# A change to a kernel

A Trainium2 kernel in Tile for eight cores. Each change is traced through the code before it is run; then its result is given, and at the end why.

## The inputs

From the reference program:

~~~python
kernel_name = 'mk_seq_postln_d2_jaxref_r8_9d0209'
~~~

The reference program's inputs, by name, type and shape, before any split over the cores:

~~~text
L0_attn_input: bfloat16 [8, 512, 128]
L0_attn_qkv: bfloat16 [128, 3, 16, 64]
L0_attn_q_bias: bfloat16 [16, 64]
L0_attn_positional: bfloat16 [32, 16, 64]
L0_attn_out_kernel: bfloat16 [1024, 128]
L0_attn_out_bias: bfloat16 [128]
L0_ffn_Wg: bfloat16 [128, 8]
L0_ffn_bg: bfloat16 [8]
L0_ffn_W1: bfloat16 [8, 128, 256]
L0_ffn_b1: bfloat16 [8, 256]
L0_ffn_W2: bfloat16 [8, 256, 128]
L0_ffn_b2: bfloat16 [8, 128]
L1_attn_wq: bfloat16 [128, 128]
L1_attn_bq: bfloat16 [128]
L1_attn_wk: bfloat16 [128, 128]
L1_attn_bk: bfloat16 [128]
L1_attn_wv: bfloat16 [128, 128]
L1_attn_bv: bfloat16 [128]
L1_attn_wo: bfloat16 [128, 128]
L1_attn_bo: bfloat16 [128]
L1_attn_wfq: bfloat16 [128, 128]
L1_attn_bfq: bfloat16 [128]
L1_attn_wfg: bfloat16 [128, 128]
L1_attn_bfg: bfloat16 [128]
L1_attn_up: bfloat16 [16, 1, 8]
L1_attn_uz: bfloat16 [16, 1, 8]
L1_ffn_gate_w: bfloat16 [128, 8]
L1_ffn_w1: bfloat16 [8, 128, 512]
L1_ffn_w2: bfloat16 [8, 512, 128]
~~~

## The kernel

This version passes the check below. Parts that the changes do not touch are left out, as marked.

~~~python
import ml_dtypes
import numpy as np
from concourse import bass, mybir
F32 = mybir.dt.float32
BF = mybir.dt.bfloat16
AF = mybir.ActivationFunctionType
ALU = mybir.AluOpType
AX = mybir.AxisListType
S_W = (3.0 * 128 * 16 * 64) ** (-0.25)
S_O = S_W * (1024 * 128) ** (-0.25)
EPS = 1e-5
CORES = ("core_a", "core_b", "hbm")
def input_shard_spec():
    return {"L0_attn_input": (CORES, None, None)}
def _const_tables():
    s, f = 512, 16
    i = np.arange(f, dtype=np.float64)
    w = 1250.0 ** (-(2 * i) / 32.0)
    t = np.arange(s, dtype=np.float64)
    ang = w[:, None] * t[None, :]
    sn, cs = np.sin(ang), np.cos(ang)
    amp = np.sqrt(2.0) * 32.0 ** (-0.5) / S_W
# ... lines 23 to 31 left out
    one = np.ones_like(u)
    kc = np.zeros((128, s))
    for g in range(4):
        for r, row in enumerate([-2 * u2h, 4 * u, -2 * one, -2 * u2h, 4 * u, -2 * one, -2 * u2l]):
            kc[32 * g + 8 + r] = row
    ident = np.eye(128)
    tri = np.triu(np.ones((128, 128)))
    tris = np.triu(np.ones((128, 128)), 1)
# ... lines 40 to 45 left out
    sel = sel.reshape(128, 1024)
    parts = [("ident", ident), ("tqe", tqe), ("tqo", tqo), ("tri", -tri), ("m16", m16), ("kc", kc), ("sel", sel), ("tris", -tris)]
    off, cols, o = {}, [], 0
    for name, a in parts:
        off[name] = (o, a.shape[1])
        cols.append(a)
        o += a.shape[1]
    return np.concatenate(cols, 1).astype(ml_dtypes.bfloat16), off, kt.astype(ml_dtypes.bfloat16)
def kernel(tc, ins, outs, stage=None):
    nc = tc.nc
    out = outs[0]
    V, A, G, T, SP = nc.vector, nc.scalar, nc.gpsimd, nc.tensor, nc.sync
    MAN = {mybir.EngineType.PE, mybir.EngineType.Activation, mybir.EngineType.DVE}
# ... lines 59 to 66 left out
    zero_d = nc.inline_tensor(np.zeros((128, 512), ml_dtypes.bfloat16), name="zeros")
    lt_d = nc.inline_tensor(np.array([[-1.0 if r < c else 0.0 for r in range(8)] for c in range(8)], np.float32), name="lt")
    cst = tc.sbuf_pool(name="cst", bufs=1)
    with cst as C, tc.sbuf_pool(name="wk", bufs=2) as W, tc.psum_pool(name="ps", bufs=2) as PS:
        made = {}
        def ct(shape, dt, name):
            if name not in made:
                made[name] = C.tile(shape, dt, name=name, tag=name)
            return made[name]
        def misc(shape, dt=F32):
            return PS.tile(shape, dt, name="m", tag="m", bufs=4)
# ... lines 78 to 99 left out
        def kt_fill(p0, p1, eng):
            for two in range(2):
                lo = 64 * (1 - two)
                eng.dma_start(out=kk4[lo:lo + 64, p0:p1, two, :], in_=kt_d[:, :].unsqueeze(1).to_broadcast([64, p1 - p0, 512]))
# ... lines 104 to 108 left out
        for k, nm in enumerate(("bq", "bk", "bv")):
            G.dma_start(out=vrow5[k:k + 1, :], in_=ins["L1_attn_" + nm][:].unsqueeze(0))
        for k, nm in enumerate(("up", "uz")):
            G.dma_start(out=vrow5[3 + k:4 + k, :], in_=ins["L1_attn_" + nm][:, :, :].rearrange("n o d -> o (n d)"))
        SP.dma_start(out=tabs[:, 1152:], in_=tab_d[:, 1152:])
# ... lines 114 to 156 left out
        def late_loads(after):
            for dst in (kkz[0:1, 0, 0:1], f1[0:1, 0, 0:1], f2[0:1, 0, 0, 0:1]):
                G.tensor_copy(dst, after)
            SP.dma_start(out=kkz[:], in_=zero_d[:, :].unsqueeze(1).to_broadcast([128, 16, 512]))
            SP.dma_start(out=f1[:], in_=ins["L1_ffn_w1"][:, :, :].rearrange("e d f -> d e f"))
            SP.dma_start(out=f2[:], in_=ins["L1_ffn_w2"][:, :, :].rearrange("e (f u) d -> f e u d", u=4))
        def tb(name, rows=128):
            o, n = off[name]
            return tabs[0:rows, o:o + n]
        ident, tri, tris = tb("ident"), tb("tri"), tb("tris")
        sel = tb("sel").rearrange("x (e c) -> x e c", e=8)
        tqs = (tb("tqe"), tb("tqo"))
        ppbd = ct([128, 8, 128], BF, "ppbd")
        V.memset(ppbd[:], 0.0)
# ... lines 171 to 189 left out
        def wq_transposes(hf):
            ps = misc([128, 4, 128], BF)
            for p in range(4):
                T.transpose(ps[:, p, :], wq[:, (4 * hf + p) * 128:(4 * hf + p + 1) * 128], ident)
            V.tensor_copy(wqT[:, 4 * hf:4 * hf + 4, :], ps[:])
        def wq_copies(hf):
            for two, a in ((0, 0), (1, 3)):
                d, x = wqr[:, 4 * hf:4 * hf + 4, a, :], wq3[:, 4 * hf:4 * hf + 4, two, :]
                if hf:
                    G.tensor_copy(d, x)
                else:
                    A.activation(d, x, AF.Copy)
        def wq_fold(p0, p1):
            ps = misc([128, p1 - p0, 128])
            for p in range(p0, p1):
                T.matmul(ps[:, p - p0, :], lhsT=wqT[:, p, :], rhs=ppbd[:, p, :], start=True, stop=True)
            V.tensor_copy(wqr[:, p0:p1, 1:3, :].rearrange("x p a h -> x p (a h)"), ps[:])
        def start():
            wm = misc([128, 128])
            def warm0(n):
                for _ in range(n):
                    T.matmul(wm[:], lhsT=onesb[:, 0:128], rhs=onesb[:, 0:128], start=True, stop=True)
# ... lines 212 to 223 left out
            for i in range(4):
                T.transpose(xh[i // 2][:, i % 2, :], x_sb[:, i, :], ident)
            A.activation(xT[:, 0:256], xh[0][:].rearrange("x i t -> x (i t)"), AF.Copy)
            V.tensor_copy(xT[:, 256:512], xh[1][:].rearrange("x i t -> x (i t)"))
# ... lines 228 to 230 left out
        def start_bias():
            ps = misc([128, 8])
            for p in range(8):
                T.matmul(ps[64:128, p:p + 1], lhsT=ppbd[:, p, 0:64], rhs=vcb[:, p:p + 1], start=True, stop=True)
                T.matmul(ps[0:64, p:p + 1], lhsT=ppbd[:, p, 64:128], rhs=vcb[:, p:p + 1], start=True, stop=True)
            V.tensor_scalar(bqr[64:128, :, 0], ps[64:128, :], 1.0 / S_W, None, ALU.mult)
            V.tensor_scalar(bqr[0:64, :, 1], ps[0:64, :], 1.0 / S_W, None, ALU.mult)
            V.tensor_scalar(bqr[0:64, :, 0], vcb[0:64, :], 1.0 / S_W, None, ALU.mult)
            V.tensor_scalar(bqr[64:128, :, 1], vcb[64:128, :], 1.0 / S_W, None, ALU.mult)
# ... lines 240 to 243 left out
        def vproj(half, j):
            ps = misc([128, 512])
            T.matmul(ps[:], lhsT=xT[:, j * 128:(j + 1) * 128], rhs=wv[:, half * 512:(half + 1) * 512], start=True, stop=True)
            A.activation(vx[j][:, half * 8:half * 8 + 8, 0:64], ps[:].rearrange("t (n h) -> t n h", h=64), AF.Copy)
        def qproj(n, h, mid=None):
            p, two, c = n // 2, n % 2, slice(256 * h, 256 * h + 256)
            ps = misc([128, 256])
            T.matmul(ps[:], lhsT=wqr[:, p, 2 * two:2 * two + 2, :].rearrange("x a h -> x (a h)"), rhs=xT[:, c], start=True, stop=True)
            if mid:
                mid()
            V.scalar_tensor_tensor(qr[:, n, c], ps[:], bqr[:, p, two:two + 1], tqs[two][:, c], ALU.add, ALU.mult)
        def kproj(p):
# ... lines 256 to 262 left out
            ks = W.tile([128, 512], BF, name="ks", tag="ks", bufs=2)
            A.activation(ks[:, lo:512], ps[:], AF.Copy)
            G.tensor_copy(kk[64:128, 2 * p + 1, :], ks[64:128, :])
            lo = 256 if p == 0 else 0
            V.tensor_copy(kk[0:64, 2 * p, lo:512], ks[0:64, lo:512])
        def score(dst, n, j, q0, q1):
            T.matmul(dst, lhsT=kk[:, n, j * 128:(j + 1) * 128], rhs=qr[:, n, q0:q1], start=True, stop=True)
        def causal(ap_list, pattern):
            G.affine_select(ap_list, ap_list, pattern=pattern, compare_op=ALU.is_ge, fill=0.0, base=0, channel_multiplier=-1)
        SC = S_W / 8.0
        units = [(0, n) for n in range(16)] + [(2, n) for n in range(16)] + [(3, n) for n in range(16)]
        def s0(u, P0):
            i, n = u
            s = P0.tile([128, 512], F32, name="S0", tag="S0", bufs=2)
            if i == 0:
                score(s[:, 0:256], n, 0, 0, 256)
                score(s[:, 256:384], n, 1, 128, 256)
            else:
                for j in range(i + 1):
                    score(s[:, j * 128:(j + 1) * 128], n, j, i * 128, (i + 1) * 128)
            return s
        def exp0(u, s):
            i, n = u
            w = 512 if i == 3 else 384
            pt = W.tile([128, 512], BF, name=("pta", "", "ptb", "ptc")[i], tag="pt", bufs=6)
            A.activation(pt[:, 0:w], s[:, 0:w], AF.Exp, scale=SC)
            if i == 0:
                causal(pt[:, 0:384].rearrange("k (c b) -> k c b", b=128)[:, 0:3:2, :], [[0, 2], [1, 128]])
            else:
                causal(pt[:, i * 128:(i + 1) * 128], [[1, 128]])
            return pt
        def pv0(u, pt, st, P0):
            i, n = u
            if i == 0:
                if n % 2 == 0:
                    st["o"] = P0.tile([128, 2, 2, 65], F32, name="o0", tag="o0", bufs=2)
# ... lines 299 to 306 left out
            else:
                if n % 4 == 0:
                    st["o"] = P0.tile([128, 4, 65], F32, name="o0", tag="o0", bufs=2)
# ... lines 310 to 312 left out
                if n % 4 == 3:
                    V.reciprocal(rl[:, i, n - 3:n + 1], o[:, :, 64])
                    V.tensor_tensor(osb[:, i, n - 3:n + 1, :], o[:, :, 0:64],
                                    rl[:, i, n - 3:n + 1].unsqueeze(2).to_broadcast([128, 4, 64]), ALU.mult)
        bg = []
        def advance():
            for g in list(bg):
                if next(g, "end") == "end":
                    bg.remove(g)
        def unsafe(rs, shape):
            b0 = ct(shape, F32, "x2o_2")
            b1_ = ct(shape, F32, "x2o_3")
            bad = ct([128, 1], F32, "uns2")
            badb = ct([128, 1], BF, "uns3")
            V.tensor_scalar(b0[:], rs, 1e-25, None, ALU.is_lt)
            V.scalar_tensor_tensor(b1_[:], rs, 1e20, b0[:], ALU.is_gt, ALU.add, accum_out=bad[:])
            V.tensor_copy(badb[:], bad[:])
            return badb
        def rows(s, scale, vs, d, dst):
            mx = W.tile([128, 1], F32, name="mx", tag="mx", bufs=2)
            V.tensor_reduce(mx[:], s, AX.X, ALU.max)
            V.tensor_scalar(mx[:], mx[:], -scale, None, ALU.mult)
            pr = W.tile([128, 512], BF, name="pr", tag="pt", bufs=6)
            A.activation(pr[:], s, AF.Exp, scale=scale, bias=mx[:])
            ps = misc([128, 4, 128], BF)
            for j in range(4):
                T.transpose(ps[:, j, :], pr[:, j * 128:(j + 1) * 128], ident)
            pt = W.tile([128, 4, 128], BF, name="prT", tag="pt", bufs=6)
            V.tensor_copy(pt[:], ps[:])
# ... lines 342 to 344 left out
            lr = W.tile([128, 1], F32, name="lr", tag="lr", bufs=2)
            V.reciprocal(lr[:], o[:, d:d + 1])
            V.tensor_scalar(dst, o[:, 0:d], lr[:], None, ALU.mult)
        K = {}
        def prep():
# ... lines 350 to 368 left out
            ps = misc([128, 128], BF)
            T.transpose(ps[:], w1s["wq"][:], ident)
            V.tensor_copy(lqT[:], ps[:])
            yield
# ... lines 373 to 398 left out
            for k in range(2):
                G.tensor_scalar(upz[:, k, :], tb("m16"), vcol[:, 11 + k:12 + k], -2.0, ALU.mult, ALU.mult)
                G.tensor_scalar(up1[:, k, :], tb("m16"), vcol[:, 11 + k:12 + k], None, ALU.mult)
            yield
            bqk = ct([128, 8], F32, "bqk")
# ... lines 404 to 417 left out
            for a in range(4):
                V.tensor_scalar(kcb[:, a, :], tb("kc"), bqk[:, 4 + a:5 + a], None, ALU.add)
                yield
        def stats(pre, mv):
            st = W.tile([128, 6], F32, name="st", tag="st", bufs=4)
            V.bn_stats(st[:], pre)
            V.bn_aggr(mv, st[:])
        def rstd(rs, var):
            A.activation(rs, var, AF.Ln, bias=epsc[:])
            A.activation(rs, rs, AF.Exp, scale=-0.5)
# ... lines 428 to 435 left out
        def to_rows(i):
            SP.dma_start(out=x3[32 * i:32 * i + 32, :, :], in_=x2[:, i, :])
        def post0(tl, act, pad=True):
            nt, N, c0, tag = len(tl), 128 * len(tl), 128 * tl[0], f"_{tl[0]}"
            mv = ct([128, nt, 2], F32, "mv" + tag)
            rs = ct([128, nt], F32, "rs" + tag)
            for k, i in enumerate(tl):
                ot = W.tile([128, 8, 128], BF, name="ot", tag="ot", bufs=2)
                ps = misc([128, 8, 128], BF)
                for c in range(8):
                    T.transpose(ps[:, c, :], osb[:, i, 2 * c:2 * c + 2, :].rearrange("t n h -> t (n h)"), ident)
                yield
                if act(k):
                    A.activation(ot[:], ps[:], AF.Copy)
                else:
                    V.tensor_copy(ot[:], ps[:])
                yield
                ps = misc([128, 128])
                for c in range(8):
                    T.matmul(ps[:], lhsT=ot[:, c, :], rhs=wo0[:, c, :], start=c == 0, stop=c == 7)
                yield
                V.scalar_tensor_tensor(x1[:, i, :], ps[:], S_O, K["xb"][:, i, :], ALU.mult, ALU.add)
                stats(x1[:, i, :], mv[:, k, :])
            yield
            rstd(rs[:], mv[:, :, 1])
            yield
            for k, i in enumerate(tl):
                V.tensor_scalar(x1[:, i, :], x1[:, i, :], mv[:, k, 0:1], rs[:, k:k + 1], ALU.subtract, ALU.mult)
            yield
            xt16 = ct([128, N], BF, "xt16" + tag)
            xtl = ct([128, N], BF, "xtl" + tag)
            ps = misc([128, N])
            for k, i in enumerate(tl):
                T.transpose(ps[:, k * 128:(k + 1) * 128], x1[:, i, :], id32[:])
            yield
            A.activation(xt16[:], ps[:], AF.Copy)
            V.tensor_tensor(xtl[:], ps[:], xt16[:], ALU.subtract)
            yield
            def up(e0):
                hh = W.tile([128, 2, 2, N], BF, name="h", tag="h1" if tl[0] == 3 else f"hm{nt}", bufs=4 if tl[0] == 3 else 3)
                if nt == 2:
                    for e in (e0, e0 + 1):
                        ph = misc([128, 2, N])
                        for u in range(2):
                            T.matmul(ph[:, u, :], lhsT=w1[:, e, bass.ds(u, 128, step=2)], rhs=xt16[:], start=True, stop=True)
                        for u in range(2):
                            if act(e):
                                A.activation(hh[:, e - e0, u, :], ph[:, u, :], AF.Relu, bias=K["b1T"][:, u, e:e + 1])
                            else:
                                V.tensor_scalar(hh[:, e - e0, u, :], ph[:, u, :], K["b1T"][:, u, e:e + 1], 0.0, ALU.add, ALU.max)
                else:
                    ph = misc([128, 2, 2, N])
                    for e in (e0, e0 + 1):
                        for u in range(2):
                            T.matmul(ph[:, e - e0, u, :], lhsT=b1[:, bass.ds(u, 128, step=2)], rhs=sel[:, e, 0:N], start=True, stop=False)
                            T.matmul(ph[:, e - e0, u, :], lhsT=w1[:, e, bass.ds(u, 128, step=2)], rhs=xt16[:], start=False, stop=True)
                    if act(e0 // 2):
                        A.activation(hh[:], ph[:], AF.Relu)
                    else:
                        V.tensor_scalar(hh[:], ph[:], 0.0, None, ALU.max)
                return hh
            lg = misc([128, nt, 8])
            for k in range(nt):
                T.matmul(lg[:, k, :], lhsT=xt16[:, k * 128:(k + 1) * 128], rhs=wgb[:], start=True, stop=False)
                T.matmul(lg[:, k, :], lhsT=xtl[:, k * 128:(k + 1) * 128], rhs=wgb[:], start=False, stop=True)
            hs = {0: up(0)}
            lt = ct([128, nt, 8], F32, "lt" + tag)
            V.tensor_tensor(lt[:], lg[:], K["bgB"][:].unsqueeze(1).to_broadcast([128, nt, 8]), ALU.add)
            m8 = ct([128, nt, 8], F32, "m8" + tag)
            for k in range(nt):
                V.max(m8[:, k, :], lt[:, k, :])
            ee = ct([128, nt, 8], F32, "ee" + tag)
            V.tensor_tensor(ee[:], lt[:], m8[:, :, 0:1].to_broadcast([128, nt, 8]), ALU.subtract)
            yield
            A.activation(ee[:], ee[:], AF.Exp)
            hs[2] = up(2)
            yield
            cu = ct([128, nt, 8], F32, "cu" + tag)
            den = ct([128, nt], F32, "den" + tag)
            for k in range(nt):
                V.scalar_tensor_tensor(cu[:, k, :], lt[:, k, :], m8[:, k, 1:2], ee[:, k, :], ALU.is_ge, ALU.mult, accum_out=den[:, k:k + 1])
            V.reciprocal(den[:], den[:])
            V.tensor_tensor(cu[:], cu[:], den[:].unsqueeze(2).to_broadcast([128, nt, 8]), ALU.mult)
            def combine(e0, y):
                for e in (e0, e0 + 1):
                    for k, i in enumerate(tl):
                        if nt == 1 and e % 2 == 1:
                            if e == 1:
                                V.tensor_scalar(x2o[:], y[:, k, e - e0, :], cu[:, k, e:e + 1], None, ALU.mult)
                            else:
                                V.scalar_tensor_tensor(x2o[:], y[:, k, e - e0, :], cu[:, k, e:e + 1], x2o[:], ALU.mult, ALU.add)
                        else:
                            V.scalar_tensor_tensor(x2[:, i, :], y[:, k, e - e0, :], cu[:, k, e:e + 1],
                                                   (x1 if e == 0 else x2)[:, i, :], ALU.mult, ALU.add)
                if nt == 1 and e0 == 6:
                    V.tensor_tensor(x2[:, tl[0], :], x2[:, tl[0], :], x2o[:], ALU.add)
            x2o = ct([128, 128], F32, "x2o" + tag) if nt == 1 else None
            y = None
            if nt == 1:
                hs[4] = up(4)
                yield
            for e0 in range(0, 8, 2):
                y0, y = y, misc([128, nt, 2, 128])
                for e in (e0, e0 + 1):
                    for k in range(nt):
                        T.matmul(y[:, k, e - e0, :], lhsT=sel[:, e, :], rhs=b2[:], start=True, stop=False)
                        for u in range(2):
                            T.matmul(y[:, k, e - e0, :], lhsT=hs[e0][:, e - e0, u, k * 128:(k + 1) * 128], rhs=w2[:, e, u, :],
                                     start=False, stop=u == 1)
                if nt == 1 and e0 == 0:
                    hs[6] = up(6)
                if e0 > 0:
                    combine(e0 - 2, y0)
                if tl[0] == 3 and e0 == 4:
                    pc = c_early()
                if tl[0] == 3 and e0 == 6:
                    warm(WM[0])
                yield
                if e0 + 4 < 8 and nt == 2:
                    hs[e0 + 4] = up(e0 + 4)
                    yield
            combine(6, y)
            for k, i in enumerate(tl):
                stats(x2[:, i, :], mv[:, k, :])
            yield
            rstd(rs[:], mv[:, :, 1])
            yield
            for k, i in enumerate(tl):
                V.tensor_scalar(x2b[:, i, :], x2[:, i, :], mv[:, k, 0:1], rs[:, k:k + 1], ALU.subtract, ALU.mult)
            yield
            ps = misc([128, N], BF)
            for k, i in enumerate(tl):
                T.transpose(ps[:, k * 128:(k + 1) * 128], x2b[:, i, :], ident)
            yield
            g = {0: 0, 2: 1, 3: 2}[tl[0]]
            A.activation(x2T[:, c0:c0 + N], ps[:], AF.Copy, accum_out=xs[:, g:g + 1])
            for k, i in enumerate(tl):
                G.tensor_scalar(x2[:, i, :], x2[:, i, :], mv[:, k, 0:1], rs[:, k:k + 1], ALU.subtract, ALU.mult)
                to_rows(i)
            yield
            if tl[0] == 3:
                c_mean(pc)
                set_up_p(0, 1)
            na = 4 // nt
            for b in range(nt):
                ps = misc([128, na, N])
                for a in range(na):
                    T.matmul(ps[:, a, :], lhsT=K["wkp"][:, na * b + a, :, :].rearrange("x g r -> x (g r)"), rhs=x2T[:, c0:c0 + N], start=True, stop=True)
                V.tensor_tensor(kk1[:, na * b:na * b + na, c0:c0 + N], ps[:], K["kcb"][:, na * b:na * b + na, c0:c0 + N], ALU.add)
                if tl[0] != 3:
                    yield
            for gr in range(4):
                r = slice(32 * gr, 32 * gr + 32)
                SP.dma_start(out=kkz[:].rearrange("x (a g) k -> x a g k", g=4)[r, :, gr, c0:c0 + N], in_=kk1[r, :, c0:c0 + N])
            if tl[0] == 3:
                set_up_a(0, 1)
                pq0 = set_up_q(0)
                set_up_p(1, 4)
                warm(WM[1])
                set_up_b(0, 1)
            for j in tl:
                ps = misc([128, 128])
                T.matmul(ps[:], lhsT=x2T[:, j * 128:(j + 1) * 128], rhs=w1s["wv"][:], start=True, stop=True)
                if act(1):
                    A.activation(v1[j][:, :, 0:8], ps[:].rearrange("t (n d) -> t n d", d=8), AF.Copy)
                else:
                    V.tensor_copy(v1[j][:, :, 0:8], ps[:].rearrange("t (n d) -> t n d", d=8))
                if tl[0] != 3:
                    yield
            if tl[0] == 3:
                warm(WM[2])
                set_up_c(0)
                set_up_d(0, pq0)
        ccol = ct([128, 1], F32, "ccol")
        th = ct([128, 512], F32, "th")
        thb = ct([128, 512], BF, "thb")
        wz = ct([128, 4, 32], F32, "wz")
        sg = ct([128, 4, 16], F32, "sg")
        g3 = ct([128, 4, 3, 16], F32, "g3")
        qqa = ct([128, 4, 4, 128], BF, "qqa")
        qq = [qqa[:, i, :, :] for i in range(4)]
        def c_early():
            ps = misc([128, 1])
            T.matmul(ps[:], lhsT=K["bc_row"][:], rhs=ones32[:, 0:1], start=True, stop=False)
            for g in range(2):
                T.matmul(ps[:], lhsT=K["wgl"][:], rhs=xs[:, g:g + 1], start=False, stop=False)
            return ps
        def c_mean(ps):
            T.matmul(ps[:], lhsT=K["wgl"][:], rhs=xs[:, 2:3], start=False, stop=True)
            V.tensor_copy(ccol[:], ps[:])
        def set_up_p(i0, i1):
            c = slice(i0 * 128, i1 * 128)
            ps = misc([128, (i1 - i0) * 128])
            T.matmul(ps[:].rearrange("k (i p) -> k i p", p=128), lhsT=K["wc"][:], rhs=x2q[:, i0:i1, :], start=True, stop=True)
            V.tensor_scalar(th[:, c], ps[:], ccol[:], 15.0, ALU.add, ALU.min)
        def set_up_a(i0, i1):
            c = slice(i0 * 128, i1 * 128)
            A.activation(th[:, c], th[:, c], AF.Exp, scale=2.0)
            A.activation(th[:, c], th[:, c], AF.Ln, bias=1.0)
            A.activation(thb[:, c], th[:, c], AF.Exp, scale=-1.0)
        def set_up_b(i0, i1):
            ps = misc([128, i1 - i0, 32])
            for i in range(i0, i1):
                T.matmul(ps[:, i - i0, :], lhsT=thb[:, i * 128:(i + 1) * 128], rhs=K["upz"][:].rearrange("k a n -> k (a n)"), start=True, stop=False)
                T.matmul(ps[:, i - i0, :], lhsT=onesb[:, 0:128], rhs=K["up1"][:].rearrange("k a n -> k (a n)"), start=False, stop=True)
            t = slice(i0, i1)
            A.activation(wz[:, t, :], ps[:], AF.Exp, scale=-1.0)
            A.activation(wz[:, t, :], wz[:, t, :], AF.Ln, bias=1.0)
            A.activation(g3[:, t, 0, :], wz[:, t, 16:32], AF.Exp, scale=2.0)
            A.activation(sg[:, t, :], wz[:, t, 0:16], AF.Exp, scale=-1.0)
            V.scalar_tensor_tensor(g3[:, t, 1, :], sg[:, t, :], -0.5, g3[:, t, 0, :], ALU.add, ALU.mult)
            V.scalar_tensor_tensor(g3[:, t, 2, :], sg[:, t, :], -0.5, g3[:, t, 1, :], ALU.add, ALU.mult)
        def set_up_c(i):
            ci = K["cf"][:, i, :, :, :].rearrange("t a g r -> t r (a g)")
            V.tensor_copy(ci[:, 8:11, :], g3[:, i, :, :])
            V.tensor_tensor(ci[:, 11:14, :], g3[:, i, :, :], ci[:, 8:11, :], ALU.subtract)
            V.tensor_copy(ci[:, 14, :], g3[:, i, 0, :])
        def set_up_q(i):
            ps = misc([128, 4, 128])
            T.matmul(ps[:], lhsT=sel[0:1, 1, :], rhs=sel[0:1, 0:4, :], start=True, stop=False)
            for a in range(4):
                T.matmul(ps[:, a, :], lhsT=K["wqp"][:, a, :, :].rearrange("x g r -> x (g r)"), rhs=x2q[:, i, :], start=False, stop=False)
            return ps
        def set_up_d(i, ps=None):
            for a in range(4):
                if ps is None and a == 0:
                    pq = misc([128, 4, 128])
                if ps is None:
                    T.matmul(pq[:, a, :], lhsT=K["wqp"][:, a, :, :].rearrange("x g r -> x (g r)"), rhs=x2q[:, i, :], start=True, stop=False)
                T.matmul((ps or pq)[:, a, :], lhsT=K["cf"][:, i, a, :, :].rearrange("t g r -> t (g r)"), rhs=ident, start=False, stop=ps is None or a == 3)
            ps = ps or pq
            for a0, a1 in ((0, 1), (1, 4)) if i == 0 else ((0, 4),):
                V.tensor_tensor(qqa[:, i, a0:a1, :], ps[:, a0:a1, :], K["bqk"][:, a0:a1].unsqueeze(2).to_broadcast([128, a1 - a0, 128]), ALU.add)
        WM = (20, 8, 14)
        warmer = []
        def warm(n):
            for r in range(n):
                T.matmul(warmer[0][:, r % 4, :], lhsT=ident, rhs=tb("kc")[:, 0:128], start=True, stop=True)
        def set_up_rest():
            set_up_a(1, 4)
            yield from [None] * 4
            set_up_b(1, 4)
            yield from [None] * 4
            for i in (1, 2, 3):
                set_up_c(i)
                yield
                set_up_d(i)
                yield
        with tc.psum_pool(name="p0", bufs=2) as P0:
            start()
            qproj(0, 0, start_bias)
            kproj(0)
            s = s0(units[0], P0)
            qproj(1, 0)
            wq_fold(1, 4)
            vproj(0, 0)
            qproj(2, 0)
            kproj(1)
            vproj(0, 1)
            vjobs = {4: (1, 0), 5: (1, 1), 9: (0, 2), 10: (0, 3), 11: (1, 2), 13: (1, 3)}
            st = {}
            pts = {}
            def step(t):
                nonlocal s
                if t < 48:
                    pts[t] = exp0(units[t], s)
                if t + 1 < 48:
                    s = s0(units[t + 1], P0)
                if t + 3 < 16:
                    qproj(t + 3, 0)
                if 0 <= t - 11 < 16:
                    qproj(t - 11, 1)
                if t >= 2:
                    pv0(units[t - 2], pts.pop(t - 2), st, P0)
                if t % 2 == 0 and t // 2 + 2 < 8:
                    kproj(t // 2 + 2)
                if t in vjobs:
                    vproj(*vjobs[t])
                if t == 1:
                    wq_transposes(1)
                    wq_copies(1)
                if t == 2:
                    wq_fold(4, 8)
                if t == 6:
                    bg.append(prep())
                if t == 13:
                    late_loads(qr[0:1, 14, 0:1])
                if t == 18:
                    bg.append(post0((0, 1), lambda e: e in (0, 1, 3, 4, 6)))
                if t == 43:
                    bg.append(post0((2,), lambda e: True))
                advance()
            with tc.manual_schedule(engines={mybir.EngineType.PE}):
                for t in range(16):
                    step(t)
            for t in range(16, 50):
                step(t)
        cxs = ct([128, 4, 16, 8], BF, "cxs")
        yt16 = ct([128, 4, 128], BF, "yt16")
        ytl = ct([128, 4, 128], BF, "ytl")
        msk = ct([128, 4, 8], BF, "msk")
        ysb = ct([128, 4, 128], F32, "ysb")
        def s1(t, P1):
            i, n = t // 16, t % 16
            s = P1.tile([128, 4, 128], F32, name="S1", tag="S1", bufs=3)
            for j in range(4):
                T.matmul(s[:, j, :], lhsT=kkz[:, n, j * 128:(j + 1) * 128], rhs=qq[i][:, n // 4, :], start=True, stop=True)
            return s
        def exp1(s):
            pt = W.tile([128, 4, 128], BF, name="pt1", tag="pt", bufs=6)
            A.activation(pt[:], s[:], AF.Exp)
            return pt
        def pv1(t, pt, o):
            n = t % 16
            for j in range(4):
                T.matmul(o[:, n, :], lhsT=pt[:, j, :], rhs=v1[j][:, n, :], start=j == 0, stop=j == 3)
        def evac1(i, o):
            V.reciprocal(rl1[:, i, :], o[:, :, 8])
            V.tensor_tensor(cxs[:, i, :, :], o[:, :, 0:8], rl1[:, i, :].unsqueeze(2).to_broadcast([128, 16, 8]), ALU.mult)
        def chain1(i, o, gap=1):
            evac1(i, o)
            yield from [None] * gap
            ps = misc([128, 128], BF)
            T.transpose(ps[:], cxs[:, i, :, :].rearrange("t n d -> t (n d)"), ident)
            cxT = W.tile([128, 128], BF, name="cxT", tag="cxT", bufs=2)
            V.tensor_copy(cxT[:], ps[:])
            yield from [None] * gap
            ps = misc([128, 128])
            T.matmul(ps[:], lhsT=cxT[:], rhs=w1s["wo"][:], start=True, stop=False)
            T.matmul(ps[:], lhsT=onesb[:, 0:128], rhs=K["bvo"][:], start=False, stop=True)
            V.tensor_tensor(x3[:, i, :], ps[:], x3[:, i, :], ALU.add)
            mv = W.tile([128, 1, 2], F32, name="mv", tag="mv", bufs=2)
            rs = W.tile([128, 1], F32, name="rs", tag="rs", bufs=2)
# ... lines 769 to 772 left out
            V.tensor_scalar(x3[:, i, :], x3[:, i, :], mv[:, 0, 0:1], rs[:, 0:1], ALU.subtract, ALU.mult)
            yield from [None] * gap
            ps = misc([128, 128])
            T.transpose(ps[:], x3[:, i, :], id32[:])
            V.tensor_copy(yt16[:, i, :], ps[:])
            V.tensor_tensor(ytl[:, i, :], ps[:], yt16[:, i, :], ALU.subtract)
            vr[i] = mv, rs
            yield from [None] * gap
            lg = misc([128, 8])
            T.matmul(lg[:], lhsT=yt16[:, i, :], rhs=gwb[:], start=True, stop=False)
            T.matmul(lg[:], lhsT=ytl[:, i, :], rhs=gwb[:], start=False, stop=True)
            m8 = W.tile([128, 8], F32, name="n8", tag="n8", bufs=2)
            V.max(m8[:], lg[:])
            ee = W.tile([128, 8], F32, name="e1", tag="e1", bufs=2)
# ... lines 787 to 790 left out
        def ffn_parts(i):
            mp = ct([128, 4, 8], F32, "mp4")
            hs, ys = {}, {}
            def up(e, P1=None):
                ph = P1.tile([128, 4, 128], F32, name="S1", tag="S1", bufs=3) if P1 else misc([128, 4, 128])
                for u in range(4):
                    T.matmul(ph[:, u, :], lhsT=f1[:, e, bass.ds(u, 128, step=4)], rhs=yt16[:, i, :], start=True, stop=True)
                hs[e] = h = W.tile([128, 4, 128], BF, name="h1", tag="h1", bufs=4)
                if e in RELU1[i]:
                    A.activation(h[:], ph[:], AF.Relu)
                else:
                    V.tensor_scalar(h[:], ph[:], 0.0, None, ALU.max)
            def down(e, fill=0):
                ys[e] = y = misc([128, 128])
                for _ in range(fill):
                    T.matmul(y[:], lhsT=ident, rhs=tri, start=True, stop=True)
                for u in range(4):
                    T.matmul(y[:], lhsT=hs[e][:, u, :], rhs=f2[:, e, u, :], start=u == 0, stop=u == 3)
            def combine(e):
                V.scalar_tensor_tensor(ysb[:, i, :], ys[e][:], mp[:, i, e:e + 1], (x3 if e == 0 else ysb)[:, i, :], ALU.mult, ALU.add)
            def gates():
                V.reciprocal(pw[:, i:i + 1], pw[:, i:i + 1])
                V.tensor_scalar(mp[:, i, :], msk[:, i, :], pw[:, i:i + 1], None, ALU.mult)
            def norm_b():
                mv, rs = vr[i]
                V.tensor_scalar(mvb[:, i, 0:1], mv[:, 0, 1:2], rs[:], rs[:], ALU.mult, ALU.mult)
                rstd(r0[:, i:i + 1], mvb[:, i, 0:1])
                G.tensor_scalar(oB[:, i, :], x3[:, i, :], r0[:, i:i + 1], None, ALU.mult)
            def norm_a():
                st = W.tile([128, 6], F32, name="st", tag="st", bufs=4)
                V.bn_stats(st[:], ysb[:, i, :])
                V.bn_aggr(mvb[:, i, 1:3], st[:])
                rr = W.tile([128, 1], F32, name="rr", tag="rr", bufs=2)
                rstd(rr[:], mvb[:, i, 2:3])
                if i == 3:
                    V.tensor_scalar(oA[:, i, :], ysb[:, i, :], mvb[:, i, 1:2], keep[:, 3:4], ALU.subtract, ALU.mult)
                    final(2)
                    V.scalar_tensor_tensor(ob[:, 3, :], oA[:, 3, :], rr[:], oB[:, 3, :], ALU.mult, ALU.add)
                else:
                    G.tensor_scalar(oA[:, i, :], ysb[:, i, :], mvb[:, i, 1:2], rr[:], ALU.subtract, ALU.mult)
                    G.tensor_tensor(oA[:, i, :], oA[:, i, :], oB[:, i, :], ALU.subtract)
            return up, down, combine, gates, norm_b, norm_a
        def ffn1(i, parts):
            up, down, combine, gates, norm_b, norm_a = parts
            for e in range(8):
                up(e)
                if e >= 3:
                    combine(e - 3)
# ... lines 839 to 854 left out
        def positions():
            ps = misc([128, 4, 8])
            T.matmul(ps[:].rearrange("t i e -> t (i e)"), lhsT=cap[:].to_broadcast([1, 128]), rhs=ones32[:, 0:32], start=True, stop=False)
            for i in range(4):
                for j in range(4):
                    T.matmul(ps[:, i, :], lhsT=tri if j <= i else tris, rhs=msk[:, j, :], start=False, stop=False)
            return ps
        def counts(badb, slot, dst):
            ps = misc([1, 9])
            for i in range(4):
                T.matmul(ps[:, 0:8], lhsT=onesb[:, 0:1], rhs=msk[:, i, :], start=i == 0, stop=i == 3)
            T.matmul(ps[:, 8:9], lhsT=badb[:], rhs=onesb[:, 0:1], start=True, stop=True)
            V.tensor_copy(cnt[:], ps[:])
            inc = cc.remote_dma_broadcast_einops(dst[:], cnt[:], remote_sem=cc.sems[slot], repeat="R p f -> S p R f")
            cc.wait_inc(cc.sems[slot], inc, acquire=[dst[:]])
        def keeps(src, ps):
            om = ct([1, 8, 8], F32, "om")
            thr = ct([1, 8], F32, "thr")
            V.tensor_tensor(om[:], src[:, :, 0:8], ltr[:].unsqueeze(2).to_broadcast([1, 8, 8]), ALU.mult)
            V.tensor_reduce(thr[:], om[:].rearrange("p r e -> p e r"), AX.X, ALU.add)
            T.matmul(ps[:], lhsT=ones32[:], rhs=thr[:].unsqueeze(1).to_broadcast([1, 4, 8]), start=False, stop=True)
            pq = ct([128, 4, 8], F32, "pq")
            V.tensor_tensor(pq[:], ps[:], msk[:], ALU.mult)
            V.tensor_reduce(keep[:], pq[:], AX.X, ALU.add)
            V.tensor_scalar(keep[:], keep[:], 0.0, None, ALU.is_gt)
        def final(i):
            V.scalar_tensor_tensor(ob[:, i, :], oA[:, i, :], keep[:, i:i + 1], oB[:, i, :], ALU.mult, ALU.add)
        def bcast(slot, dst, i0, i1):
            return cc.remote_dma_broadcast_einops(dst, ob[:, i0:i1, :].rearrange("p i d -> p (i d)"), remote_sem=cc.sems[slot], repeat="R p f -> S p R f")
        def outs_(slot, inc, dst, i0, i1):
            cc.wait_inc(cc.sems[slot], inc, acquire=[dst])
            SP.dma_start(out=out[:, :, :].rearrange("r (p i) d -> p r i d", i=4)[:, :, i0:i1, :],
                         in_=dst.rearrange("p r (i d) -> p r i d", d=128))
        mvb = ct([128, 4, 3], F32, "mvb")
        r0 = ct([128, 4], F32, "r0")
        pw = ct([128, 4], F32, "pw")
        oA = ct([128, 4, 128], F32, "oA")
        oB = ct([128, 4, 128], F32, "oB")
        cap = ct([1, 1], F32, "cap")
        G.memset(cap[:], 160.5)
        keep = ct([128, 4], F32, "keep")
        cnt = ct([1, 9], F32, "cnt")
        allc = ct([1, 8, 9], F32, "allc")
        allc2 = ct([1, 8, 9], F32, "allc2")
        flag = ct([1, 1], mybir.dt.int32, "flag")
        ob = ct([128, 4, 128], BF, "ob")
        oall = [ct([128, 8, 256], BF, "oallA"), ct([128, 8, 256], BF, "oallB"), kk[:, 0:8, :]]
        groups = [list(range(8))]
        RELU1 = ((1, 3, 5), (1, 3, 5), (1, 2, 3, 4, 5, 6, 7), (0, 1, 2, 3, 4, 5, 6, 7))
        bg.append(post0((3,), lambda e: True))
        with tc.psum_pool(name="p1", bufs=2) as P1:
            with tc.manual_schedule(engines=MAN):
                dm = P1.tile([128, 4, 128], F32, name="o1", tag="o1", bufs=1)
                warmer.append(dm)
                rounds = 0
                while bg:
                    advance()
                    if rounds < 9:
                        warm(5)
                    rounds += 1
            def with_max():
                neg = wq[:, 0:896]
                for h in range(0, 128, 16):
                    SP.dma_start(out=neg[h:h + 16, :], in_=neg_d[h:h + 16, :])
                with tc.For_i(0, 16, 1) as n:
                    with tc.For_i(0, 4, 1) as i:
                        s = misc([128, 512])
                        q = qr[:, bass.ds(n, 1), bass.ds(i * 128, 128)].rearrange("p o k -> p (o k)")
                        T.matmul(s[:], lhsT=q, rhs=kk[:, bass.ds(n, 1), :].rearrange("p o k -> p (o k)"), start=True, stop=False)
                        T.matmul(s[:], lhsT=ident, rhs=neg[:, bass.ds(384 - i * 128, 512)], start=False, stop=True)
                        rows(s[:], SC, lambda j: vx[j][:, bass.ds(n, 1), :].rearrange("p o k -> p (o k)"), 64,
                             osb[:, bass.ds(i, 1), bass.ds(n, 1), :].rearrange("p i o k -> p (i o k)"))
                with tc.For_i(0, 4, 1) as i:
                    def at(t):
                        return t[:, bass.ds(i, 1), :].rearrange("p o k -> p (o k)")
                    ot = W.tile([128, 8, 128], BF, name="ot", tag="ot", bufs=2)
                    ps = misc([128, 8, 128], BF)
                    for c in range(8):
                        T.transpose(ps[:, c, :], osb[:, bass.ds(i, 1), 2 * c:2 * c + 2, :].rearrange("t o n h -> t (o n h)"), ident)
                    A.activation(ot[:], ps[:], AF.Copy)
                    ps = misc([128, 128])
                    for c in range(8):
                        T.matmul(ps[:], lhsT=ot[:, c, :], rhs=wo0[:, c, :], start=c == 0, stop=c == 7)
                    xa = ct([128, 128], F32, "x2o_3")
                    mv = ct([128, 2], F32, "s_mv")
                    rs = ct([128, 1], F32, "s_rs")
                    V.scalar_tensor_tensor(xa[:], ps[:], S_O, at(K["xb"]), ALU.mult, ALU.add)
                    def norm(dst, src):
                        stats(src, mv[:])
                        rstd(rs[:], mv[:, 1:2])
                        G.tensor_scalar(dst, src, mv[:, 0:1], rs[:], ALU.subtract, ALU.mult)
# ... lines 946 to 967 left out
                    with tc.For_i(0, 8, 1) as e:
# ... lines 969 to 973 left out
                        h = W.tile([128, 2, 128], BF, name="hs", tag="pt", bufs=6)
# ... lines 975 to 982 left out
                    ps = misc([128, 128], BF)
                    T.transpose(ps[:], at(x2b), ident)
                    cols = bass.ds(i * 128, 128)
                    V.tensor_copy(x2T[:, cols], ps[:])
# ... lines 987 to 999 left out
                V.tensor_reduce(xs[:, 0:1], x2T[:], AX.X, ALU.add)
                c_mean(c_early())
                set_up_p(0, 4)
                set_up_a(0, 4)
                with tc.For_i(0, 4, 1) as i:
                    ps = misc([128, 32])
                    T.matmul(ps[:], lhsT=thb[:, bass.ds(i * 128, 128)], rhs=K["upz"][:].rearrange("k a n -> k (a n)"), start=True, stop=False)
# ... lines 1007 to 1017 left out
                G.tensor_copy(ci[:, :, 14, :], g3[:, :, 0, :])
                with tc.For_i(0, 4, 1) as i:
                    ps = misc([128, 4, 128])
                    for a in range(4):
                        T.matmul(ps[:, a, :], lhsT=K["wqp"][:, a, :, :].rearrange("x g r -> x (g r)"), rhs=x2T[:, bass.ds(i, 128, step=4)], start=True, stop=False)
                        T.matmul(ps[:, a, :], lhsT=K["cf"][:, bass.ds(i, 1), a, :, :].rearrange("t o g r -> t (o g r)"), rhs=ident, start=False, stop=True)
                    V.tensor_tensor(qqa[:, bass.ds(i, 1), :, :].rearrange("p o a c -> p (o a) c"), ps[:], K["bqk"][:, 0:4].unsqueeze(2).to_broadcast([128, 4, 128]), ALU.add)
                kkz4 = kkz[:].rearrange("x (a g) k -> x a g k", g=4)
                v14 = v1a[:].rearrange("t j (a g) d -> t j a g d", g=4)
                cx4 = cxs[:].rearrange("t i (a g) d -> t i a g d", g=4)
                with tc.For_i(0, 4, 1) as a:
                    with tc.For_i(0, 4, 1) as i:
                        with tc.For_i(0, 4, 1) as g:
                            s = misc([128, 512])
                            T.matmul(s[:], lhsT=qqa[:, bass.ds(i, 1), bass.ds(a, 1), :].rearrange("p o a c -> p (o a c)"),
                                     rhs=kkz4[:, bass.ds(a, 1), bass.ds(g, 1), :].rearrange("p o g k -> p (o g k)"), start=True, stop=True)
                            rows(s[:], 1.0, lambda j: v14[:, j, bass.ds(a, 1), bass.ds(g, 1), :].rearrange("p o g k -> p (o g k)"), 8,
                                 cx4[:, bass.ds(i, 1), bass.ds(a, 1), bass.ds(g, 1), :].rearrange("p i n g d -> p (i n g d)"))
                with tc.For_i(0, 4, 1) as i:
                    def at(t):
                        return t[:, bass.ds(i, 1), :].rearrange("p o k -> p (o k)")
                    def col(t):
                        return t[:, bass.ds(i, 1)]
                    ps = misc([128, 128], BF)
                    T.transpose(ps[:], cxs[:, bass.ds(i, 1), :, :].rearrange("t o n d -> t (o n d)"), ident)
                    cxT = W.tile([128, 128], BF, name="cxT", tag="cxT", bufs=2)
                    V.tensor_copy(cxT[:], ps[:])
# ... lines 1045 to 1081 left out
                    with tc.For_i(0, 8, 1) as e:
# ... lines 1083 to 1085 left out
                        h = W.tile([128, 4, 128], BF, name="hs1", tag="pt", bufs=6)
# ... lines 1087 to 1095 left out
            def both(i, o):
                yield from chain1(i, o, 2)
                yield from ffn1(i, parts[i])
            parts = [ffn_parts(i) for i in range(4)]
            bg.append(set_up_rest())
            with tc.manual_schedule(engines={mybir.EngineType.PE}):
                ss = {0: s1(0, P1), 1: s1(1, P1)}
                pts = {}
                o = None
                for t in range(66):
# ... lines 1106 to 1110 left out
                    if t >= 2 and n == 0:
                        o = P1.tile([128, 16, 9], F32, name="o1", tag="o1", bufs=1)
                    for tt in () if t < 2 or n < 3 else range(t - 5, t - 1) if n == 3 else (t - 2,):
                        pv1(tt, pts.pop(tt), o)
                    if t >= 2 and n == 15 and t < 65:
                        bg.append(both(t // 16 - 1, o))
                    if t < 64:
                        advance()
            al = {mybir.EngineType.PE, mybir.EngineType.Activation, mybir.EngineType.DVE}
            with tc.manual_schedule(engines=al):
                assert len(bg) == 1, bg
                bg.clear()
                last = chain1(3, o)
                up, down, combine, gates, norm_b, norm_a = parts[2]
                next(last)
                gates()
                up(3, P1)
                down(0)
                up(4, P1)
                combine(0)
                next(last)
                down(1)
                up(5, P1)
                combine(1)
                next(last)
                down(2)
                next(last)
                up(6, P1)
                down(3)
                combine(2)
                norm_b()
                badb = unsafe(rls[:].rearrange("p l i n -> p (l i n)"), [128, 128])
                up(7, P1)
                down(4, 6)
                next(last)
# ... lines 1146 to 1149 left out
                next(last, None)
            with tc.collective(replica_groups=groups, shared_outs=[allc[:], allc2[:], oall[0][:], oall[1][:], oall[2]], sems=5) as cc:
                with tc.manual_schedule(engines=al):
                    up3, down3, combine3, gates3, norm_b3, norm_a3 = parts[3]
                    up3(0, P1)
# ... lines 1155 to 1199 left out
                rv = nc.values_load(flag[0:1, 0:1], min_val=0, max_val=128 * 128)
                with tc.If(rv > 0, preferred_fallthrough_block=True):
                    with_max()
                    counts(badb, 3, allc2)
# ... lines 1204 to 1208 left out
~~~

## The check

Each version is built for the chip and then run in the instruction-level simulator with its race detector on. The run must end, and the outputs must be finite and agree with the reference within bounds. A version can fail by a data race, a semaphore race, a deadlock, NaN or inf, wrong values, a read of memory that it has not written, or a refusal by the build. The simulator fills memory that was never written with NaN and refuses most reads of bytes that still belong to an earlier tile. Tile gives a tile its slot at its first write; tiles of one tag take their slots in the order in which the code first writes them, while other ready work may be reordered; a deadlock over slots is found when the kernel is built.

## Change 1, to the kernel above

~~~diff
--- before.py
+++ after.py
@@ -722,7 +722,7 @@
                     late_loads(qr[0:1, 14, 0:1])
                 if t == 18:
                     bg.append(post0((0, 1), lambda e: e in (0, 1, 3, 4, 6)))
-                if t == 43:
+                if t == 49:
                     bg.append(post0((2,), lambda e: True))
                 advance()
             with tc.manual_schedule(engines={mybir.EngineType.PE}):
@@ -910,7 +910,7 @@
                 while bg:
                     advance()
                     if rounds < 9:
-                        warm(5)
+                        warm(6)
                     rounds += 1
             def with_max():
                 neg = wq[:, 0:896]
~~~

### Trace

1. The diff, hunk by hunk.
   - Hunk 1: `if t == 43:` becomes `if t == 49:`. It moves when `post0((2,), ...)` joins `bg`. This touches tiles tagged `_2`, tags `ot`, `hm1`, `st`, PSUM tag `m`, and `xs[:, 1:2]`, `x2T[:, 256:384]`, `kk1`, `kkz`, `v1[2]`.
   - Hunk 2: `warm(5)` becomes `warm(6)`. This adds matmuls into `warmer[0]`, the `o1` tile `dm`.

2. Are the inputs of `post0((2,))` ready at t=49? `units` holds 16 entries each for i=0, 2, 3, and `pv0(units[t - 2], ...)` runs units 16..31 at t=18..33. So `osb[:, 2]` precedes the new start. The loop `range(16, 50)` ends at t=49, and `advance()` follows the append in that step, so exactly one segment runs there. Before the change, t=43..49 ran seven.

3. Segments of `post0` for `nt == 1`, cut at its yields: 1 transposes, 2 `ot`, 3 `wo0`, 4 `x1` and stats, 5 `rstd`, 6 normalise, 7 transpose, 8 `xt16`, 9 `lg` and `up(0)`, 10 `up(2)`, 11 `up(4)`, 12 e0=0, 13 e0=2, 14 e0=4, 15 e0=6, 16 `combine(6)`, 17 `rstd`, 18 `x2b`, 19 transpose, 20 `x2T` with `accum_out=xs[:, g:g + 1]`, 21 `kk1`. For tile 3, segment 21 also holds `c_mean(pc)` and the set-up work.

4. Rounds of `while bg: advance()`, counted from 0. `post0((3,))` is appended afterwards, so it runs after `post0((2,))` in each round.
   - Old: round r runs segment 8+r of tile 2, then 1+r of tile 3.
   - New: segment 2+r of tile 2, then 1+r of tile 3.
   - `post0((0, 1))`, appended at t=18, needs about 29 advances and ends near t=46, so `xs[:, 0:1]` is written.

5. Does the smaller lag overfill `m`, with four slots, under the fixed PE, ACT and DVE order?
   - Round 11: tile 2 holds one `y`; tile 3, segment 12, adds `y` and the `ph` of `up(6)`: three.
   - Round 12: tile 2 has `y0` and `y` beside tile 3's one: three. Tile 3's segment 13 gives three again.
   - Round 13: tile 2's `y`, tile 3's `y0` and `y`: three; `combine(2)` frees one before `c_early()` takes its tile.
   - Round 14: `combine(6)` empties tile 2; tile 3 has two `y` and `pc`.
   - Round 19: `pc`, tile 3's transpose and tile 2's `kk1` tile: three.

   No allocation needs a fifth slot. `hm1` has three buffers for four tiles, but `up(6)` follows the matmuls that last read `hs[0]`. No slot cycle appears.

6. Who writes what `c_early` reads? At e0=4, tile 3 runs `pc = c_early()`, which does `for g in range(2): T.matmul(ps[:], lhsT=K["wgl"][:], rhs=xs[:, g:g + 1], ...)`. Column 1 is written by tile 2, since `g = {0: 0, 2: 1, 3: 2}[tl[0]]`, in segment 20.
   - Old: `c_early` is in round 13, where tile 2 runs segment 21; segment 20 was round 12. The write comes first.
   - New: `c_early` is in round 13, where tile 2 is at segment 15. Segment 20 comes in round 18, five rounds later.

   The read therefore precedes its producer in traced order. Tile derives dependencies from that order, so the later activation waits on the matmul and not the reverse.

7. Could an earlier line fill `xs[:, 1:2]`? The creation of `xs` is in left-out lines, and no printed line before round 13 writes column 1. `V.tensor_reduce(xs[:, 0:1], ...)` in `with_max` comes later and touches column 0. On the printed lines the matmul meets bytes never written. Had an unseen memset zeroed them, the mean would lack tile 2 and `ccol` would be wrong; that path fails too, as values.

8. Remaining reads at tile 3's segment 21, round 20: `set_up_p(0, 1)` reads `x2q`, whose definition is left out. Tile 2's `x2T` columns come in round 18, so the lag suffices there. Tile 2's `v1` and `kkz` work falls in rounds 20 and 21, before `s1`.

9. `warm(6)`: the nine rounds issue 54 matmuls instead of 45, with `start=True, stop=True`, into `dm`, from the constants `ident` and `tb("kc")`. TensorE matmuls complete in program order, as the Trainium skill's TensorE page on the clock gate states, and no printed line reads `dm`. This is timing only.

10. Weighing: the early read of `xs[:, 1:2]` is fixed by program order and happens on every schedule. It is not a race, because the tracker orders the pair, though in the wrong direction. The forecast is a failure at `c_early`'s second `wgl` matmul, a read of unwritten memory. NaN reaching `ccol` is the nearest alternative form, and wrong values follow if an unseen line zeroes `xs`.

Verdict before the run: it reads memory that it has not written, or goes out of bounds (chance of passing: 4 in 100).

### Result

The version read memory that it had not written, or went out of bounds.

~~~text
concourse.bass_interp.WorkerFailure: Worker process crashed during simulation: 1 (exit code 1), 2 (exit code 1), 3 (exit code 1), 4 (exit code 1), 5 (exit code 1), 6 (exit code 1), 7 (exit code 1), 8 (exit code 1)
Worker 1 raised RuntimeError: Attempt to read data for sbuf tensor xs_226 (id: 65) accessed memory that's uninitialized
(The other workers' errors are in this exception's `raised`, and on stderr.)
~~~

## Trying a fix

Step 6 found it: the message's uninitialized `xs_226` is `xs`, whose column 1 `c_early` reads in round 13, before tile 2's round-18 activation. Column 1 must be read after round 18; `c_mean`, in round 20, already reads column 2, so the late start stays.

~~~diff
--- before.py
+++ after.py
@@ -618,9 +618,9 @@
             ps = misc([128, 1])
             T.matmul(ps[:], lhsT=K["bc_row"][:], rhs=ones32[:, 0:1], start=True, stop=False)
-            for g in range(2):
-                T.matmul(ps[:], lhsT=K["wgl"][:], rhs=xs[:, g:g + 1], start=False, stop=False)
+            T.matmul(ps[:], lhsT=K["wgl"][:], rhs=xs[:, 0:1], start=False, stop=False)
             return ps
         def c_mean(ps):
-            T.matmul(ps[:], lhsT=K["wgl"][:], rhs=xs[:, 2:3], start=False, stop=True)
+            for g in (1, 2):
+                T.matmul(ps[:], lhsT=K["wgl"][:], rhs=xs[:, g:g + 1], start=False, stop=g == 2)
             V.tensor_copy(ccol[:], ps[:])
         def set_up_p(i0, i1):
~~~

Round 20 reads column 1 two rounds after its write, and the four matmuls keep their order, their operands and one closing `stop`, in `with_max` too. `pc` lives over the same rounds, so `m` needs no more slots. The remaining risk is a second early read in a left-out line, such as the definition of `x2q`, or a slot cycle from the smaller lag; the printed order shows neither, with `x2T` complete by round 19. Chance of passing: 91 in 100.

The patched version passed the check.

The patched version passes, though it was not run on a chip. `c_early` still reads column 0 in round 13, so column 1 was the unwritten one. The patch cures the fault: each column is now read after its write, and tile 2's late start and `warm(6)` stay. It gives up only the early issue of one accumulating matmul, now beside column 2's. The feared early read of `x2q` did not show, and no other printed place needs mending.

## Why change 1 failed

Dependencies follow traced order, so a later write waits for an earlier read; this comes from the language. What protected these lines before was one round of lead: tile 2 had seven advances before the rounds, so its write fell in round 12.

A chip would be harmed (not run): the matmul would take leftover bytes instead of tile 2's sum, and `ccol` would be wrong without any error.

The trace in hindsight. The forecast was right, and by the true cause. Step 6 decided it, with the segment count of steps 3 and 4.

Step 8 has one false detail: "Tile 2's `v1` and `kkz` work falls in rounds 20 and 21". Both stand in segment 22, which is round 20; segment 23, in round 21, only ends the generator.

The slot counts of step 5 and the 54 against 45 matmuls of step 9 hold, and the patched version, which keeps the smaller lag and `warm(6)`, passes. Step 7 left open an unseen memset of `xs`; the failing run closes that doubt. Step 8's `x2q` rests on a left-out line; the patched version reaches that read and passes.

To carry over. When a change moves the start of one of several generators advanced in turn, count the yields to each shared tile's write and read, since Tile takes their order from the trace and will not put a late producer first.
